# Deeper software pipelining of the pair loop across Tensor, Scalar and Vector engines, with constant loads moved to the SP queue under separate semaphores

A Trainium2 kernel in raw Bass, reviewed for correctness before it was run.

## The reference

~~~python
import numpy as np
import jax
import jax.numpy as jnp
def _softmax(x, axis=-1):
    return jax.nn.softmax(x, axis=axis)
def _gelu(x):
    return jax.nn.gelu(x, approximate=True)
def _silu(x):
    return jax.nn.silu(x)
def _sigmoid(x):
    return jax.nn.sigmoid(x)
def _layernorm(x, axis=-1, eps=1e-05):
    m = jnp.mean(x, axis=axis, keepdims=True)
    v = jnp.var(x, axis=axis, keepdims=True)
    return (x - m) / jnp.sqrt(v + eps)
def _scatter_add(tgt, idx, src, axis=0):
    return tgt.at[idx].add(src)
def _segment_sum(src, seg, n):
    return jax.ops.segment_sum(src, seg, n)
kernel_name = 'mk_rec_standalone_d1_rec_r8_7b5d07'
def setup_inputs(seed: int=0):
    np.random.seed(seed)
    _w = jnp.asarray
    def _rec_inputs():
        import jax
        import jax.numpy as jnp
        _rk = jax.random.key(seed)
        r_padded_embeddings = -0.000161372 + 0.999968 * jax.random.normal(jax.random.fold_in(_rk, 1), (512, 200, 128), jnp.float32)
        r_lengths = jax.random.randint(jax.random.fold_in(_rk, 2), (512,), 1, 200, jnp.int32)
        return (r_padded_embeddings, r_lengths)
    r_padded_embeddings, r_lengths = _rec_inputs()
    def _L0_rec_setup():
        import jax, jax.numpy as jnp
        import numpy as np
        LN_EPS = 1e-05
        key = jax.random.key(seed)
        k1, k2, k3 = jax.random.split(key, 3)
        B, L, D = (512, 200, 128)
        padded_embeddings = jax.random.normal(k1, (B, L, D), dtype=jnp.float32)
        lengths = jnp.maximum(jax.random.randint(k2, (B,), 0, L), 1).astype(jnp.int64)
        w_att = jax.random.normal(k3, (D,), dtype=jnp.float32) * (1.0 / np.sqrt(D))
        b_att = jnp.zeros((1,), dtype=jnp.float32)
        ln_gamma = jnp.ones((D,), dtype=jnp.float32)
        ln_beta = jnp.zeros((D,), dtype=jnp.float32)
        return {'padded_embeddings': padded_embeddings, 'lengths': lengths, 'w_att': w_att, 'b_att': b_att, 'ln_gamma': ln_gamma, 'ln_beta': ln_beta}
    _L0_rec_all = _L0_rec_setup()
    _L0_rec_in = {k: v for k, v in _L0_rec_all.items() if k in ('w_att', 'b_att', 'ln_gamma', 'ln_beta')}
    del _L0_rec_all
    return {'r_padded_embeddings': r_padded_embeddings, 'r_lengths': r_lengths, 'L0_rec_w_att': _L0_rec_in['w_att'], 'L0_rec_b_att': _L0_rec_in['b_att'], 'L0_rec_ln_gamma': _L0_rec_in['ln_gamma'], 'L0_rec_ln_beta': _L0_rec_in['ln_beta']}
def reference(r_padded_embeddings, r_lengths, L0_rec_w_att, L0_rec_b_att, L0_rec_ln_gamma, L0_rec_ln_beta):
    import jax
    import jax.numpy as jnp
    def _L0_rec_ref(padded_embeddings, lengths, w_att, b_att, ln_gamma, ln_beta):
        import jax, jax.numpy as jnp
        import numpy as np
        LN_EPS = 1e-05
        scores = jnp.einsum('bld,d->bl', padded_embeddings, w_att) + b_att[0]
        L = padded_embeddings.shape[1]
        mask = jnp.arange(L)[None, :] < lengths[:, None]
        scores = jnp.where(mask, scores, -jnp.inf)
        attn = jax.nn.softmax(scores, axis=-1)
        pooled = jnp.einsum('bld,bl->bd', padded_embeddings, attn)
        mu = jnp.mean(pooled, axis=-1, keepdims=True)
        var = jnp.var(pooled, axis=-1, keepdims=True)
        normed = (pooled - mu) * jax.lax.rsqrt(var + LN_EPS)
        return normed * ln_gamma + ln_beta
    y = _L0_rec_ref(r_padded_embeddings, r_lengths, L0_rec_w_att, L0_rec_b_att, L0_rec_ln_gamma, L0_rec_ln_beta)
    return y
_drawn_inputs = setup_inputs
def setup_inputs(seed=0):
    import zlib
    import numpy as np
    out = dict(_drawn_inputs(seed))
    spreads = {'L0_rec_ln_gamma': (1.0, 0.2), 'L0_rec_ln_beta': (0.0, 0.1)}
    factors = {}
    for name, (base, spread) in spreads.items():
        noise = np.random.default_rng([zlib.crc32(name.encode()), seed]).standard_normal(out[name].shape)
        drawn = base * np.exp(spread * noise) if base else spread * noise
        out[name] = jnp.asarray(drawn.astype(out[name].dtype))
    for name, factor in factors.items():
        out[name] = (out[name] * factor).astype(out[name].dtype)
    return out
~~~

## The kernel before

This version passed the check below.

~~~python
from contextlib import ExitStack
import concourse.bass as bass
from concourse import mybir
ALU = mybir.AluOpType
ACT = mybir.ActivationFunctionType
AX_X = mybir.AxisListType.X
F32 = mybir.dt.float32
I32 = mybir.dt.int32
P = 128
LN_EPS = 1e-5
MASKED = -3.0e38
def attention_pool_layernorm(nc, x, lengths, w_att, b_att, ln_gamma, ln_beta, out):
    B, L, D = x.shape
    SEGS = 8
    ROWS = L // SEGS
    TB = P // SEGS
    TILES = B // TB
    PB = 2 * TB
    GROUPS = P // PB
    SLOTS = 2 * GROUPS
    ROUNDS = TILES // SLOTS
    DVE_ROWS = 17
    POOL_ROWS = ROWS - DVE_ROWS
    assert L % SEGS == 0 and D == P and PB == 32 and TILES % SLOTS == 0
    x_tiles = x.rearrange("(t b) (s j) d -> t (b s) (j d)", b=TB, s=SEGS)
    out_rounds = out.rearrange("(g p) d -> g p d", p=P)
    len_tiles = lengths.rearrange("(t b) -> t b", b=TB)
    with ExitStack() as ctx:
        def sb(name, shape, dt=F32):
            return ctx.enter_context(nc.sbuf_tensor(name, shape, dt))
        def psum(name, shape):
            return ctx.enter_context(nc.psum_tensor(name, shape, F32))
        def sem(name):
            return ctx.enter_context(nc.semaphore(name))
        xs = [sb(f"x_slot{s}", [P, ROWS, D]) for s in range(SLOTS)]
        w_rep = sb("w_rep", [P, D])
        gamma_rep = sb("gamma_rep", [P, D])
        beta_rep = sb("beta_rep", [P, D])
        b_rep = sb("b_rep", [P, 1])
        ident = sb("ident", [P, P])
        sel = sb("sel", [P, 3 * TB])
        fold = sb("fold", [P, PB])
        len_i = sb("len_i", [TILES, TB], I32)
        len_f = sb("len_f", [TILES, TB])
        len_off = sb("len_off", [TILES, TB])
        len_end = sb("len_end", [TILES, TB])
        len_exp = sb("len_exp", [TILES, TB, SEGS])
        len_p = sb("len_p", [P, TILES])
        pos = sb("pos", [P, ROWS])
        is_pad = sb("is_pad", [P, TILES, ROWS])
        penalty = sb("penalty", [P, TILES, ROWS])
        dve_prods = sb("dve_prods", [P, 2, DVE_ROWS, D])
        prods = sb("prods", [P, 2, POOL_ROWS, D])
        scores = sb("scores", [P, 2, 2, ROWS])
        masked = sb("masked", [P, 2, 2, ROWS])
        seg_max = sb("seg_max", [P, 2, 2])
        batch_max = sb("batch_max", [2, 2, TB])
        neg_max_exp = sb("neg_max_exp", [2, 2, TB, SEGS])
        neg_max = sb("neg_max", [P, 2, 2])
        probs = sb("probs", [P, 2, 2, ROWS])
        seg_sum = sb("seg_sum", [P, 2, 2])
        weights = sb("weights", [P, 2, 2, ROWS, PB])
        partial = sb("partial", [P, 2, D])
        inv_sum = sb("inv_sum", [P, 1])
        pooled = sb("pooled", [P, ROUNDS, D])
        stats = sb("stats", [P, ROUNDS, 6])
        mean_var = sb("mean_var", [P, ROUNDS, 2])
        var_eps = sb("var_eps", [P, ROUNDS])
        std = sb("std", [P, ROUNDS])
        rstd = sb("rstd", [P, ROUNDS])
        normed = sb("normed", [P, ROUNDS, D])
        scaled = sb("scaled", [P, ROUNDS, D])
        result = sb("result", [P, ROUNDS, D])
        w_ps = psum("w_ps", [P, 512])
        len_ps = psum("len_ps", [P, 512])
        seg_max_ps = psum("seg_max_ps", [P, 512])
        neg_max_ps = psum("neg_max_ps", [P, 512])
        partial_ps = [psum(f"partial_ps{k}", [P, 512]) for k in range(2)]
        pooled_ps = psum("pooled_ps", [P, 512])
        consts_landed = sem("consts_landed")
        x_landed = [sem(f"x_landed{s}") for s in range(SLOTS)]
        tiles_summed = sem("tiles_summed")
        sel_step = sem("sel_step")
        consts_made = sem("consts_made")
        setup_dve = sem("setup_dve")
        len_exp_ready = sem("len_exp_ready")
        len_p_ready = sem("len_p_ready")
        w_ps_ready = sem("w_ps_ready")
        prods_ready = sem("prods_ready")
        dve_scores = sem("dve_scores")
        act_scores = sem("act_scores")
        masked_ready = sem("masked_ready")
        seg_max_ready = sem("seg_max_ready")
        seg_max_turned = sem("seg_max_turned")
        batch_max_ready = sem("batch_max_ready")
        neg_max_spread = sem("neg_max_spread")
        neg_max_turned = sem("neg_max_turned")
        neg_max_ready = sem("neg_max_ready")
        probs_ready = sem("probs_ready")
        weights_ready = sem("weights_ready")
        partial_copied = sem("partial_copied")
        pooled_summed = sem("pooled_summed")
        pooled_read = sem("pooled_read")
        inv_ready = sem("inv_ready")
        pooled_ready = sem("pooled_ready")
        stats_ready = sem("stats_ready")
        mean_ready = sem("mean_ready")
        var_ready = sem("var_ready")
        std_ready = sem("std_ready")
        rstd_ready = sem("rstd_ready")
        normed_ready = sem("normed_ready")
        scaled_ready = sem("scaled_ready")
        result_ready = sem("result_ready")
        out_written = sem("out_written")
        def row_vector(v):
            return v.rearrange("(o d) -> o d", o=1)
        block = ctx.enter_context(nc.Block())
        @block.sync
        def _(sp):
            def load(g, s):
                sp.dma_start(xs[s][:, :, :].rearrange("p j d -> p (j d)"),
                             x_tiles[g * SLOTS + s]).then_inc(x_landed[s], 16)
            for s in range(SLOTS):
                load(0, s)
            with sp.Fori(1, ROUNDS) as g:
                for s in range(SLOTS):
                    sp.wait_ge(tiles_summed, (g - 1) * SLOTS + s + 1)
                    load(g, s)
            for g in range(ROUNDS):
                sp.wait_ge(result_ready, g + 1)
                sp.dma_start(out_rounds[g], result[:, g, :]).then_inc(out_written, 16)
            sp.wait_ge(out_written, 16 * ROUNDS)
        @block.gpsimd
        def _(pool):
            pool.memset(ident[:, :], 1.0).then_inc(sel_step, 1)
            pool.memset(sel[:, :], 1.0).then_inc(sel_step, 1)
            pool.wait_ge(sel_step, 2)
            pool.affine_select(out=ident[:, :], in_=ident[:, :], compare_op=ALU.is_equal, fill=0.0, base=0,
                               pattern=[[-1, P]], channel_multiplier=1).then_inc(consts_made, 1)
            pool.affine_select(out=sel[:, :], in_=sel[:, :], compare_op=ALU.is_ge, fill=0.0, base=SEGS * TB,
                               pattern=[[-SEGS, 3 * TB]], channel_multiplier=1).then_inc(sel_step, 1)
            pool.wait_ge(sel_step, 3)
            pool.affine_select(out=sel[:, :], in_=sel[:, :], compare_op=ALU.is_ge, fill=0.0,
                               base=SEGS - 1 - SEGS * TB,
                               pattern=[[SEGS, 3 * TB]], channel_multiplier=-1).then_inc(consts_made, 1)
            pool.iota(pos[:, :], pattern=[[1, ROWS]], base=0, channel_multiplier=ROWS,
                      allow_small_or_imprecise_dtypes=True).then_inc(consts_made, 1)
            pool.iota(len_off[:, :], pattern=[[L, TB]], base=0, channel_multiplier=0,
                      allow_small_or_imprecise_dtypes=True).then_inc(consts_made, 1)
            pool.memset(weights[:, :, :, :, :].rearrange("p a b j c -> p (a b j c)"), 0.0).then_inc(consts_made, 1)
            def multiply(g, i, k, first):
                s = 2 * i + k
                pool.wait_ge(x_landed[s], 16 * (g + 1))
                if s == 0 and first:
                    pool.wait_ge(consts_landed, 80)
                if s >= 2 or not first:
                    pool.wait_ge(act_scores, SLOTS * g + s - 1)
                pool.tensor_tensor(prods[:, k, :, :], xs[s][:, DVE_ROWS:ROWS, :],
                                   w_rep[:, :].unsqueeze(1).to_broadcast([P, POOL_ROWS, D]),
                                   ALU.mult).then_inc(prods_ready, 1)
            def spread(n, par, first):
                if first:
                    pool.wait_ge(consts_made, 5)
                pool.wait_ge(probs_ready, n + 1)
                for k in range(2):
                    pool.tensor_tensor(
                        weights[:, par, k, :, k * TB:(k + 1) * TB],
                        probs[:, par, k, :].unsqueeze(2).to_broadcast([P, ROWS, TB]),
                        sel[:, TB:2 * TB].unsqueeze(1).to_broadcast([P, ROWS, TB]),
                        ALU.mult).then_inc(weights_ready, 1)
            def round_(g, first):
                for i in range(GROUPS):
                    multiply(g, i, 0, first)
                    multiply(g, i, 1, first)
                    if i > 0 or not first:
                        n = GROUPS * g + i - 1
                        if i >= 3 or not first:
                            pool.wait_ge(tiles_summed, 2 * (n - 1))
                        spread(n, (i - 1) % 2, first)
            round_(0, True)
            with pool.Fori(1, ROUNDS) as g:
                round_(g, False)
            pool.wait_ge(tiles_summed, 2 * (GROUPS * ROUNDS - 2))
            spread(GROUPS * ROUNDS - 1, 1, False)
        @block.scalar
        def _(act):
            act.dma_start(w_rep[:, :], row_vector(w_att).broadcast_to([P, D])).then_inc(consts_landed, 16)
            act.dma_start(len_i[:, :], len_tiles).then_inc(consts_landed, 16)
            act.dma_start(b_rep[:, :], row_vector(b_att).broadcast_to([P, 1])).then_inc(consts_landed, 16)
            act.dma_start(gamma_rep[:, :], row_vector(ln_gamma).broadcast_to([P, D])).then_inc(consts_landed, 16)
            act.dma_start(beta_rep[:, :], row_vector(ln_beta).broadcast_to([P, D])).then_inc(consts_landed, 16)
            act.wait_ge(consts_landed, 80)
            act.copy(w_ps[:, 0:D], w_rep[:, :]).then_inc(w_ps_ready, 1)
            def sum_rows(g, i, k, first, lo, hi):
                s = 2 * i + k
                if lo == 0:
                    act.wait_ge(prods_ready, SLOTS * g + s + 1)
                    if k == 0 and (i >= 2 or not first):
                        act.wait_ge(masked_ready, GROUPS * g + i - 1)
                for r in range(lo, hi):
                    done = act.activation(prods[:, k, r, :], prods[:, k, r, :], ACT.Copy,
                                          accum_out=scores[:, i % 2, k, DVE_ROWS + r:DVE_ROWS + r + 1])
                    if r == POOL_ROWS - 1:
                        done.then_inc(act_scores, 1)
            def spread_max(n, par):
                act.wait_ge(batch_max_ready, n + 1)
                act.activation(neg_max_exp[:, par, :, :],
                               batch_max[:, par, :].unsqueeze(2).to_broadcast([2, TB, SEGS]),
                               ACT.Copy, scale=-1.0).then_inc(neg_max_spread, 1)
            def exponentials(n, par):
                act.wait_ge(neg_max_turned, n + 1)
                act.copy(neg_max[:, par, :], neg_max_ps[:, 0:2]).then_inc(neg_max_ready, 1)
                act.wait_ge(neg_max_ready, n + 1)
                for k in range(2):
                    done = act.activation(probs[:, par, k, :], masked[:, par, k, :], ACT.Exp,
                                          bias=neg_max[:, par, k:k + 1], accum_out=seg_sum[:, par, k:k + 1])
                done.then_inc(probs_ready, 1)
            def copy_partial(n, par):
                act.wait_ge(tiles_summed, 2 * n + 2)
                act.copy(partial[:, par, :], partial_ps[par][:, 0:D]).then_inc(partial_copied, 1)
            half = POOL_ROWS // 2
            def round_(g, first):
                for i in range(GROUPS):
                    n = GROUPS * g + i
                    before = i > 0 or not first
                    if i >= 2 or not first:
                        copy_partial(n - 2, i % 2)
                    sum_rows(g, i, 0, first, 0, POOL_ROWS)
                    sum_rows(g, i, 1, first, 0, half)
                    if before:
                        spread_max(n - 1, (i - 1) % 2)
                    sum_rows(g, i, 1, first, half, POOL_ROWS)
                    if before:
                        exponentials(n - 1, (i - 1) % 2)
            round_(0, True)
            with act.Fori(1, ROUNDS) as g:
                round_(g, False)
            last = GROUPS * ROUNDS - 1
            copy_partial(last - 1, 0)
            spread_max(last, 1)
            exponentials(last, 1)
            for g in range(ROUNDS):
                if g == ROUNDS - 1:
                    copy_partial(last, 1)
                act.wait_ge(var_ready, g + 1)
                act.activation(std[:, g:g + 1], var_eps[:, g:g + 1], ACT.Sqrt).then_inc(std_ready, 1)
        @block.tensor
        def _(pe):
            pe.wait_ge(consts_made, 5)
            pe.wait_ge(len_exp_ready, 1)
            pe.matmul(len_ps[:, 0:TILES], len_exp[:, :, :].rearrange("t b s -> t (b s)"),
                      ident[0:TILES, 0:TILES], start=True, stop=True).then_inc(len_p_ready, 1)
            def pair(g, i, first):
                n = GROUPS * g + i
                par = i % 2
                pe.wait_ge(seg_max_ready, n + 1)
                pe.matmul(seg_max_ps[0:2, 0:P], seg_max[:, par, :], ident[:, :],
                          start=True, stop=True).then_inc(seg_max_turned, 1)
                pe.wait_ge(neg_max_spread, n + 1)
                pe.matmul(neg_max_ps[:, 0:2], neg_max_exp[:, par, :, :].rearrange("t b s -> t (b s)"),
                          ident[0:2, 0:2], start=True, stop=True).then_inc(neg_max_turned, 1)
                for m in range(2 * ROWS):
                    k, j = divmod(m, ROWS)
                    q = m % GROUPS
                    if j == 0:
                        pe.wait_ge(weights_ready, SLOTS * g + 2 * i + k + 1)
                    done = pe.matmul(partial_ps[par][PB * q:PB * (q + 1), 0:D], weights[:, par, k, j, :],
                                     xs[2 * i + k][:, j, :], start=(m < GROUPS), stop=(m >= 2 * ROWS - GROUPS))
                    if j == ROWS - 1:
                        done.then_inc(tiles_summed, 1)
                if i == 0 and not first:
                    pe.wait_ge(pooled_read, g)
                pe.wait_ge(partial_copied, n + 1)
                rows = slice(PB * i, PB * (i + 1))
                pe.matmul(pooled_ps[rows, 0:D], fold[:, :], partial[:, par, :], start=True, stop=True)
                pe.matmul(pooled_ps[rows, D:D + 1], sel[:, TB:3 * TB], seg_sum[:, par, 0:1],
                          start=True, stop=False)
                pe.matmul(pooled_ps[rows, D:D + 1], sel[:, 0:2 * TB], seg_sum[:, par, 1:2],
                          start=False, stop=True).then_inc(pooled_summed, 1)
            for i in range(GROUPS):
                pair(0, i, True)
            with pe.Fori(1, ROUNDS) as g:
                for i in range(GROUPS):
                    pair(g, i, False)
        @block.vector
        def _(dve):
            dve.wait_ge(consts_landed, 80)
            dve.wait_ge(consts_made, 5)
            dve.tensor_copy(len_f[:, :], len_i[:, :]).then_inc(setup_dve, 1)
            dve.tensor_reduce(fold[:, :], ident[:, :].rearrange("p (q c) -> p c q", q=GROUPS), AX_X,
                              ALU.add).then_inc(setup_dve, 1)
            dve.wait_ge(setup_dve, 2)
            dve.tensor_tensor(len_end[:, :], len_f[:, :], len_off[:, :], ALU.add).then_inc(setup_dve, 1)
            dve.wait_ge(setup_dve, 3)
            dve.tensor_copy(len_exp[:, :, :],
                            len_end[:, :].unsqueeze(2).to_broadcast([TILES, TB, SEGS])).then_inc(len_exp_ready, 1)
            dve.wait_ge(len_p_ready, 1)
            dve.tensor_copy(len_p[:, :], len_ps[:, 0:TILES]).then_inc(setup_dve, 1)
            dve.wait_ge(setup_dve, 4)
            dve.tensor_tensor(is_pad[:, :, :], pos[:, :].unsqueeze(1).to_broadcast([P, TILES, ROWS]),
                              len_p[:, :].unsqueeze(2).to_broadcast([P, TILES, ROWS]),
                              ALU.is_ge).then_inc(setup_dve, 1)
            dve.wait_ge(setup_dve, 5)
            dve.tensor_scalar(penalty[:, :, :], is_pad[:, :, :], MASKED, b_rep[:, 0:1],
                              ALU.mult, ALU.add).then_inc(setup_dve, 1)
            dve.wait_ge(setup_dve, 6)
            dve.wait_ge(w_ps_ready, 1)
            def score_rows(g, i, k, lo, hi, first):
                if lo == 0:
                    dve.wait_ge(x_landed[2 * i + k], 16 * (g + 1))
                    if i > 0 or not first:
                        dve.wait_ge(dve_scores, SLOTS * g + 2 * i + k - 1)
                for j in range(lo, hi):
                    done = dve.tensor_tensor_reduce(dve_prods[:, k, j, :], xs[2 * i + k][:, j, :], w_ps[:, 0:D],
                                                    1.0, 0.0, ALU.mult, ALU.add,
                                                    scores[:, i % 2, k, j:j + 1])
                    if j == DVE_ROWS - 1:
                        done.then_inc(dve_scores, 1)
            def mask(g, i, n, par):
                dve.wait_ge(dve_scores, 2 * n + 2)
                dve.wait_ge(act_scores, 2 * n + 2)
                t = SLOTS * g + 2 * i
                dve.tensor_tensor(masked[:, par, :, :], scores[:, par, :, :], penalty[:, bass.ds(t, 2), :],
                                  ALU.add).then_inc(masked_ready, 1)
            def segment_max(n, par):
                dve.wait_ge(masked_ready, n + 1)
                dve.tensor_reduce(seg_max[:, par, :], masked[:, par, :, :], AX_X, ALU.max).then_inc(seg_max_ready, 1)
            def across_segments(n, par):
                dve.wait_ge(seg_max_turned, n + 1)
                dve.tensor_reduce(batch_max[:, par, :],
                                  seg_max_ps[0:2, 0:P].rearrange("t (b s) -> t b s", s=SEGS),
                                  AX_X, ALU.max).then_inc(batch_max_ready, 1)
            def invert_sums(g):
                dve.wait_ge(pooled_summed, GROUPS * (g + 1))
                dve.reciprocal(inv_sum[:, :], pooled_ps[:, D:D + 1]).then_inc(inv_ready, 1)
            def divide(g):
                dve.wait_ge(inv_ready, g + 1)
                dve.tensor_scalar(pooled[:, bass.ds(g, 1), :].rearrange("p o d -> p (o d)"),
                                  pooled_ps[:, 0:D], inv_sum[:, 0:1], None,
                                  ALU.mult).then_inc(pooled_read, 1)
            def moments(g):
                dve.wait_ge(pooled_read, g + 1)
                dve.bn_stats(stats[:, bass.ds(g, 1), :].rearrange("p o d -> p (o d)"),
                             pooled[:, bass.ds(g, 1), :].rearrange("p o d -> p (o d)")).then_inc(stats_ready, 1)
            def round_(g, first):
                for i in range(GROUPS):
                    before = i > 0 or not first
                    n = GROUPS * g + i - 1
                    par = (i - 1) % 2
                    score_rows(g, i, 0, 0, 8, first)
                    if before:
                        if i > 0:
                            mask(g, i - 1, n, par)
                        else:
                            mask(g - 1, GROUPS - 1, n, par)
                    score_rows(g, i, 0, 8, 10, first)
                    if before:
                        segment_max(n, par)
                    score_rows(g, i, 0, 10, DVE_ROWS, first)
                    if before:
                        across_segments(n, par)
                    score_rows(g, i, 1, 0, DVE_ROWS, first)
                    if i == 1 and not first:
                        invert_sums(g - 1)
                    if i == 1 and not first:
                        divide(g - 1)
                        moments(g - 1)
            round_(0, True)
            with dve.Fori(1, ROUNDS) as g:
                round_(g, False)
            last = GROUPS * ROUNDS - 1
            mask(ROUNDS - 1, GROUPS - 1, last, 1)
            segment_max(last, 1)
            across_segments(last, 1)
            def variance(g):
                dve.wait_ge(stats_ready, g + 1)
                dve.bn_aggr(mean_var[:, g, :], stats[:, g, :]).then_inc(mean_ready, 1)
                dve.wait_ge(mean_ready, g + 1)
                dve.tensor_scalar(var_eps[:, g:g + 1], mean_var[:, g, 1:2], LN_EPS, None,
                                  ALU.add).then_inc(var_ready, 1)
            def normalise(g):
                dve.wait_ge(std_ready, g + 1)
                dve.reciprocal(rstd[:, g:g + 1], std[:, g:g + 1]).then_inc(rstd_ready, 1)
                dve.wait_ge(rstd_ready, g + 1)
                dve.tensor_scalar(normed[:, g, :], pooled[:, g, :], mean_var[:, g, 0:1], rstd[:, g:g + 1],
                                  ALU.subtract, ALU.mult).then_inc(normed_ready, 1)
                dve.wait_ge(normed_ready, g + 1)
                dve.tensor_tensor(scaled[:, g, :], normed[:, g, :], gamma_rep[:, :], ALU.mult).then_inc(scaled_ready, 1)
                dve.wait_ge(scaled_ready, g + 1)
                dve.tensor_tensor(result[:, g, :], scaled[:, g, :], beta_rep[:, :], ALU.add).then_inc(result_ready, 1)
            for g in range(ROUNDS - 1):
                variance(g)
            for g in range(ROUNDS - 1):
                normalise(g)
            g = ROUNDS - 1
            invert_sums(g)
            divide(g)
            moments(g)
            variance(g)
            normalise(g)
_INS = ['r_padded_embeddings', 'r_lengths', 'L0_rec_w_att', 'L0_rec_b_att', 'L0_rec_ln_gamma', 'L0_rec_ln_beta']
def kernel(**inputs):
    import numpy as _np
    import concourse.bacc as _bacc
    from concourse import mybir as _mybir
    from concourse.bass_utils import run_bass_kernel_spmd as _run
    nc = _bacc.Bacc("TRN2", target_bir_lowering=False, num_devices=1)
    arrays, args = {}, []
    for name in _INS:
        a = _np.ascontiguousarray(inputs[name])
        arrays[f"in_{name}_dram"] = a
        args.append(nc.dram_tensor(f"in_{name}_dram", a.shape, _mybir.dt.from_np(a.dtype), kind="ExternalInput").ap())
    B, _, D = inputs['r_padded_embeddings'].shape
    args.append(nc.dram_tensor("out_dram", (B, D), _mybir.dt.float32, kind="ExternalOutput").ap())
    attention_pool_layernorm(nc, *args)
    r = _run(nc, [arrays], core_ids=[0])
    return r.results[0]["out_dram"]
~~~

## The change

The change takes the softmax round trip (segment max, transpose, batch max, negate, transpose back, exponentials) off the critical path. The Tensor engine now runs behind by one pair for the k=0 weighted sum and by two pairs for the k=1 sum and the fold, with the two small transposes placed between those matmuls. The Scalar engine serves the previous pair's maximum at the start of each step and copies the partial sums later, and the Vector engine masks earlier and divides a round at step 2 instead of step 1. The five constant loads move to the SP queue, each with its own semaphore, so each consumer waits only for the constant it reads.

~~~diff
--- before.py
+++ after.py
@@ -20,8 +20,9 @@
     SLOTS = 2 * GROUPS
     ROUNDS = TILES // SLOTS
     DVE_ROWS = 17
     POOL_ROWS = ROWS - DVE_ROWS
+    MASK_AT = 6
     assert L % SEGS == 0 and D == P and PB == 32 and TILES % SLOTS == 0
     x_tiles = x.rearrange("(t b) (s j) d -> t (b s) (j d)", b=TB, s=SEGS)
     out_rounds = out.rearrange("(g p) d -> g p d", p=P)
     len_tiles = lengths.rearrange("(t b) -> t b", b=TB)
@@ -76,9 +77,13 @@
         seg_max_ps = psum("seg_max_ps", [P, 512])
         neg_max_ps = psum("neg_max_ps", [P, 512])
         partial_ps = [psum(f"partial_ps{k}", [P, 512]) for k in range(2)]
         pooled_ps = psum("pooled_ps", [P, 512])
-        consts_landed = sem("consts_landed")
+        w_landed = sem("w_landed")
+        len_landed = sem("len_landed")
+        b_landed = sem("b_landed")
+        gamma_landed = sem("gamma_landed")
+        beta_landed = sem("beta_landed")
         x_landed = [sem(f"x_landed{s}") for s in range(SLOTS)]
         tiles_summed = sem("tiles_summed")
         sel_step = sem("sel_step")
         consts_made = sem("consts_made")
@@ -119,10 +124,15 @@
         def _(sp):
             def load(g, s):
                 sp.dma_start(xs[s][:, :, :].rearrange("p j d -> p (j d)"),
                              x_tiles[g * SLOTS + s]).then_inc(x_landed[s], 16)
+            sp.dma_start(w_rep[:, :], row_vector(w_att).broadcast_to([P, D])).then_inc(w_landed, 16)
+            sp.dma_start(len_i[:, :], len_tiles).then_inc(len_landed, 16)
+            sp.dma_start(b_rep[:, :], row_vector(b_att).broadcast_to([P, 1])).then_inc(b_landed, 16)
             for s in range(SLOTS):
                 load(0, s)
+            sp.dma_start(gamma_rep[:, :], row_vector(ln_gamma).broadcast_to([P, D])).then_inc(gamma_landed, 16)
+            sp.dma_start(beta_rep[:, :], row_vector(ln_beta).broadcast_to([P, D])).then_inc(beta_landed, 16)
             with sp.Fori(1, ROUNDS) as g:
                 for s in range(SLOTS):
                     sp.wait_ge(tiles_summed, (g - 1) * SLOTS + s + 1)
                     load(g, s)
@@ -151,9 +161,9 @@
             def multiply(g, i, k, first):
                 s = 2 * i + k
                 pool.wait_ge(x_landed[s], 16 * (g + 1))
                 if s == 0 and first:
-                    pool.wait_ge(consts_landed, 80)
+                    pool.wait_ge(w_landed, 16)
                 if s >= 2 or not first:
                     pool.wait_ge(act_scores, SLOTS * g + s - 1)
                 pool.tensor_tensor(prods[:, k, :, :], xs[s][:, DVE_ROWS:ROWS, :],
                                    w_rep[:, :].unsqueeze(1).to_broadcast([P, POOL_ROWS, D]),
@@ -183,14 +193,9 @@
             pool.wait_ge(tiles_summed, 2 * (GROUPS * ROUNDS - 2))
             spread(GROUPS * ROUNDS - 1, 1, False)
         @block.scalar
         def _(act):
-            act.dma_start(w_rep[:, :], row_vector(w_att).broadcast_to([P, D])).then_inc(consts_landed, 16)
-            act.dma_start(len_i[:, :], len_tiles).then_inc(consts_landed, 16)
-            act.dma_start(b_rep[:, :], row_vector(b_att).broadcast_to([P, 1])).then_inc(consts_landed, 16)
-            act.dma_start(gamma_rep[:, :], row_vector(ln_gamma).broadcast_to([P, D])).then_inc(consts_landed, 16)
-            act.dma_start(beta_rep[:, :], row_vector(ln_beta).broadcast_to([P, D])).then_inc(consts_landed, 16)
-            act.wait_ge(consts_landed, 80)
+            act.wait_ge(w_landed, 16)
             act.copy(w_ps[:, 0:D], w_rep[:, :]).then_inc(w_ps_ready, 1)
             def sum_rows(g, i, k, first, lo, hi):
                 s = 2 * i + k
                 if lo == 0:
@@ -217,29 +222,28 @@
                 done.then_inc(probs_ready, 1)
             def copy_partial(n, par):
                 act.wait_ge(tiles_summed, 2 * n + 2)
                 act.copy(partial[:, par, :], partial_ps[par][:, 0:D]).then_inc(partial_copied, 1)
-            half = POOL_ROWS // 2
             def round_(g, first):
                 for i in range(GROUPS):
                     n = GROUPS * g + i
                     before = i > 0 or not first
+                    if before:
+                        spread_max(n - 1, (i - 1) % 2)
+                    sum_rows(g, i, 0, first, 0, 2)
+                    if before:
+                        exponentials(n - 1, (i - 1) % 2)
+                    sum_rows(g, i, 0, first, 2, POOL_ROWS)
                     if i >= 2 or not first:
                         copy_partial(n - 2, i % 2)
-                    sum_rows(g, i, 0, first, 0, POOL_ROWS)
-                    sum_rows(g, i, 1, first, 0, half)
-                    if before:
-                        spread_max(n - 1, (i - 1) % 2)
-                    sum_rows(g, i, 1, first, half, POOL_ROWS)
-                    if before:
-                        exponentials(n - 1, (i - 1) % 2)
+                    sum_rows(g, i, 1, first, 0, POOL_ROWS)
             round_(0, True)
             with act.Fori(1, ROUNDS) as g:
                 round_(g, False)
             last = GROUPS * ROUNDS - 1
-            copy_partial(last - 1, 0)
             spread_max(last, 1)
             exponentials(last, 1)
+            copy_partial(last - 1, 0)
             for g in range(ROUNDS):
                 if g == ROUNDS - 1:
                     copy_partial(last, 1)
                 act.wait_ge(var_ready, g + 1)
@@ -249,43 +253,70 @@
             pe.wait_ge(consts_made, 5)
             pe.wait_ge(len_exp_ready, 1)
             pe.matmul(len_ps[:, 0:TILES], len_exp[:, :, :].rearrange("t b s -> t (b s)"),
                       ident[0:TILES, 0:TILES], start=True, stop=True).then_inc(len_p_ready, 1)
-            def pair(g, i, first):
-                n = GROUPS * g + i
-                par = i % 2
+            def turn_max(n, par):
                 pe.wait_ge(seg_max_ready, n + 1)
                 pe.matmul(seg_max_ps[0:2, 0:P], seg_max[:, par, :], ident[:, :],
                           start=True, stop=True).then_inc(seg_max_turned, 1)
+            def turn_back(n, par):
                 pe.wait_ge(neg_max_spread, n + 1)
                 pe.matmul(neg_max_ps[:, 0:2], neg_max_exp[:, par, :, :].rearrange("t b s -> t (b s)"),
                           ident[0:2, 0:2], start=True, stop=True).then_inc(neg_max_turned, 1)
-                for m in range(2 * ROWS):
-                    k, j = divmod(m, ROWS)
+            def weighted_sums(n, i, k, lo, hi):
+                if lo == 0:
+                    pe.wait_ge(weights_ready, 2 * n + k + 1)
+                for j in range(lo, hi):
+                    m = k * ROWS + j
                     q = m % GROUPS
-                    if j == 0:
-                        pe.wait_ge(weights_ready, SLOTS * g + 2 * i + k + 1)
-                    done = pe.matmul(partial_ps[par][PB * q:PB * (q + 1), 0:D], weights[:, par, k, j, :],
+                    done = pe.matmul(partial_ps[i % 2][PB * q:PB * (q + 1), 0:D], weights[:, i % 2, k, j, :],
                                      xs[2 * i + k][:, j, :], start=(m < GROUPS), stop=(m >= 2 * ROWS - GROUPS))
                     if j == ROWS - 1:
                         done.then_inc(tiles_summed, 1)
-                if i == 0 and not first:
-                    pe.wait_ge(pooled_read, g)
+            def fold_groups(n, i):
                 pe.wait_ge(partial_copied, n + 1)
                 rows = slice(PB * i, PB * (i + 1))
+                par = i % 2
                 pe.matmul(pooled_ps[rows, 0:D], fold[:, :], partial[:, par, :], start=True, stop=True)
                 pe.matmul(pooled_ps[rows, D:D + 1], sel[:, TB:3 * TB], seg_sum[:, par, 0:1],
                           start=True, stop=False)
                 pe.matmul(pooled_ps[rows, D:D + 1], sel[:, 0:2 * TB], seg_sum[:, par, 1:2],
                           start=False, stop=True).then_inc(pooled_summed, 1)
-            for i in range(GROUPS):
-                pair(0, i, True)
+            half = ROWS // 2
+            def round_(g, first):
+                for i in range(GROUPS):
+                    n = GROUPS * g + i
+                    i1 = (i - 1) % GROUPS
+                    i2 = (i - 2) % GROUPS
+                    if i > 0 or not first:
+                        turn_max(n - 1, i1 % 2)
+                    if i >= 2 or not first:
+                        weighted_sums(n - 2, i2, 1, 0, half)
+                    if i > 0 or not first:
+                        turn_back(n - 1, i1 % 2)
+                    if i >= 2 or not first:
+                        weighted_sums(n - 2, i2, 1, half, ROWS)
+                    if i > 0 or not first:
+                        weighted_sums(n - 1, i1, 0, 0, ROWS)
+                    if i == 2 and not first:
+                        pe.wait_ge(pooled_read, g)
+                    if i >= 2 or not first:
+                        fold_groups(n - 2, i2)
+            round_(0, True)
             with pe.Fori(1, ROUNDS) as g:
-                for i in range(GROUPS):
-                    pair(g, i, False)
+                round_(g, False)
+            last = GROUPS * ROUNDS - 1
+            turn_max(last, 1)
+            weighted_sums(last - 1, GROUPS - 2, 1, 0, half)
+            turn_back(last, 1)
+            weighted_sums(last - 1, GROUPS - 2, 1, half, ROWS)
+            weighted_sums(last, GROUPS - 1, 0, 0, ROWS)
+            fold_groups(last - 1, GROUPS - 2)
+            weighted_sums(last, GROUPS - 1, 1, 0, ROWS)
+            fold_groups(last, GROUPS - 1)
         @block.vector
         def _(dve):
-            dve.wait_ge(consts_landed, 80)
+            dve.wait_ge(len_landed, 16)
             dve.wait_ge(consts_made, 5)
             dve.tensor_copy(len_f[:, :], len_i[:, :]).then_inc(setup_dve, 1)
             dve.tensor_reduce(fold[:, :], ident[:, :].rearrange("p (q c) -> p c q", q=GROUPS), AX_X,
                               ALU.add).then_inc(setup_dve, 1)
@@ -300,8 +331,9 @@
             dve.tensor_tensor(is_pad[:, :, :], pos[:, :].unsqueeze(1).to_broadcast([P, TILES, ROWS]),
                               len_p[:, :].unsqueeze(2).to_broadcast([P, TILES, ROWS]),
                               ALU.is_ge).then_inc(setup_dve, 1)
             dve.wait_ge(setup_dve, 5)
+            dve.wait_ge(b_landed, 16)
             dve.tensor_scalar(penalty[:, :, :], is_pad[:, :, :], MASKED, b_rep[:, 0:1],
                               ALU.mult, ALU.add).then_inc(setup_dve, 1)
             dve.wait_ge(setup_dve, 6)
             dve.wait_ge(w_ps_ready, 1)
@@ -346,24 +378,26 @@
                 for i in range(GROUPS):
                     before = i > 0 or not first
                     n = GROUPS * g + i - 1
                     par = (i - 1) % 2
-                    score_rows(g, i, 0, 0, 8, first)
+                    score_rows(g, i, 0, 0, MASK_AT, first)
                     if before:
                         if i > 0:
                             mask(g, i - 1, n, par)
                         else:
                             mask(g - 1, GROUPS - 1, n, par)
-                    score_rows(g, i, 0, 8, 10, first)
+                    score_rows(g, i, 0, MASK_AT, MASK_AT + 2, first)
                     if before:
                         segment_max(n, par)
-                    score_rows(g, i, 0, 10, DVE_ROWS, first)
+                    score_rows(g, i, 0, MASK_AT + 2, MASK_AT + 6, first)
                     if before:
                         across_segments(n, par)
-                    score_rows(g, i, 1, 0, DVE_ROWS, first)
-                    if i == 1 and not first:
+                    score_rows(g, i, 0, MASK_AT + 6, DVE_ROWS, first)
+                    score_rows(g, i, 1, 0, 10, first)
+                    if i == 2 and not first:
                         invert_sums(g - 1)
-                    if i == 1 and not first:
+                    score_rows(g, i, 1, 10, DVE_ROWS, first)
+                    if i == 2 and not first:
                         divide(g - 1)
                         moments(g - 1)
             round_(0, True)
             with dve.Fori(1, ROUNDS) as g:
@@ -389,8 +423,10 @@
                 dve.wait_ge(scaled_ready, g + 1)
                 dve.tensor_tensor(result[:, g, :], scaled[:, g, :], beta_rep[:, :], ALU.add).then_inc(result_ready, 1)
             for g in range(ROUNDS - 1):
                 variance(g)
+            dve.wait_ge(gamma_landed, 16)
+            dve.wait_ge(beta_landed, 16)
             for g in range(ROUNDS - 1):
                 normalise(g)
             g = ROUNDS - 1
             invert_sums(g)
~~~

## The check

The check is the build for the chip, then a run in the instruction-level simulator with its race detector on. The run must end, and the outputs must be finite and agree with the reference within bounds. The ways it can end:

A. it passes
B. a data race: two accesses to the same memory (SBUF, PSUM or DRAM) that nothing orders, a PSUM bank conflict among them
C. a semaphore race: a wait that different increments can meet, or an increment or clear that is not ordered with a wait and can change what the wait sees
D. deadlock or hang: instructions wait on each other for ever, whether the build finds the cycle, the simulator stops, or the run times out
E. NaN or inf turns up in an output or on the way
F. wrong values: finite, but they differ from the reference by more than the check allows
G. a read of memory that was never written or still holds another tile's data, or an access out of bounds
H. the build refuses the kernel: no space, an operand or instruction that the hardware rules do not allow, or a check of the builder such as low-precision accumulation
I. the chip stops the program with an error

## The review, before the run

Sizes: ROWS=25, TILES=32, GROUPS=4, SLOTS=8, ROUNDS=4, POOL_ROWS=8. Let N = 4g+i be the global step, 0 to 15.

**Deadlock (highest risk).** PE step N runs `turn_max(N-1)`, half of sum (N-2,1), `turn_back(N-1)`, the rest of (N-2,1), then (N-1,0) and `fold_groups(N-2)`.
- `turn_max(N-1)` needs DVE `mask(N-1)` in DVE step N. That needs `act_scores` 2N, reached at the end of ACT step N-1.
- `turn_back(N-1)` needs `spread_max(N-1)`, the first work of ACT step N.
- Sum (N-2,1) needs Pool `spread(N-2)` from Pool step N-1.
- Sum (N-1,0) needs `spread(N-1)`. That needs `exponentials(N-1)`, which ACT issues before `copy_partial(N-2)`, and `tiles_summed` 2(N-2), met in PE step N-1.
- `copy_partial(N-2)` waits for 2N-2, met by sum (N-2,1) in the same PE step, before the fold that waits on the copy.
- At step 4g+2, `pe.wait_ge(pooled_read, g)` needs `divide(g-1)`. That needs `pooled_summed` 4g, completed by the fold of pair 4g-1 in PE step 4g+1. DVE step 4g+2 needs from PE step 4g+2 only `turn_max`, which is issued before the wait.
- SP `load(g,7)` needs `tiles_summed` 8g, reached in PE step 4g+1. The slot is first used in step 4g+3.

No cycle.

**Counts.** Sums are issued (0,0),(0,1),(1,0),…, so `tiles_summed` still counts tiles in order and the unchanged SP and Pool thresholds hold. `2 * n + k + 1` equals the old `SLOTS * g + 2 * i + k + 1`. Step 15 ends with (14,0) and fold 13. The PE tail adds (14,1), (15,0), fold 14, (15,1) and fold 15, giving 32 sums and 16 folds. In the ACT tail, `copy_partial(15)` follows three square roots that need only variances 0 to 2, which DVE computes without it.

**PSUM.**
- `partial_ps`: pair N-1 restarts its bank in PE step N. The fold of N-3 in step N-1 already waited `partial_copied` N-2, so ACT has finished reading that bank.
- The accumulation left open between k=0 and k=1 shares its bank with no other group. The transposes and folds write other banks, so no start flag clears its bits; the Trainium skill's PSUM page makes that clearing per bank and quadrant.
- `start=(m < GROUPS)` still covers all four quadrants and m runs 0 to 49.
- `pooled_ps`: folds at i=0 and i=1 finish the previous round; the first fold of the new round is at i=2, behind `pooled_read`.
- `neg_max_ps`: `turn_back(N)` waits for `spread_max(N)`, which ACT issues after the copy out and after its own `neg_max_ready` wait.
- `seg_max_ps`: `turn_max(N)` waits for `segment_max(N)`, after `across_segments(N-1)`. Seven banks are used.

**SBUF reuse at parity distance two.**
- `seg_sum`: pair N-1 is read by the fold in PE step N+1. It is rewritten by `exponentials(N+1)` behind `turn_back(N+1)` in PE step N+2.
- `partial`: rewritten behind `tiles_summed` from two PE steps after the fold that read it.
- `probs`: `turn_back(N+1)` follows a wait for `spread(N)`, so `spread(N-1)` is finished.
- `weights`: `spread(n)` waits 2(n-1), both sums of n-2.
- `masked`: `mask(N+1)` waits `act_scores` 2N+4, after `exponentials(N-1)`.
- `scores`: ACT keeps its `masked_ready` wait; DVE's `segment_max` waits the mask.
- `prods` and `dve_prods` keep their waits on every lo==0 call.

**Row splits.** DVE covers 0–6–8–12–17 and 0–10–17. ACT covers 0–2–8 and 0–8. Each completion increment fires once per tile.

**Constants.** Pool and ACT wait `w_landed`; DVE waits `len_landed`, then `b_landed` before `penalty`, then gamma and beta before any `normalise`. Each semaphore has one DMA. No `consts_landed` use remains.

**Numerics, shapes.** Values, operand shapes and dtypes are unchanged; `i1` and `i2` keep the right slots and parities.

Least trust: `seg_sum` and `pooled_ps`, now read one or two steps later than before; both are closed by waits on the numbers above.

A 91%, B 3%, C 1%, D 2%, E 0.5%, F 1%, G 0.5%, H 0.8%, I 0.2%.
Forecast: A.

## The result

The version passed the check.

## Why

The run shows that this version ends, that the race detector finds nothing and that the outputs agree. The ordering below is read from the code. No run leaves a wait out, so every slip named here is not run. Steps are numbered N = 4g + i.

**ACT order against PE order.** In PE step N, `turn_back(n - 1, i1 % 2)` stands between the two halves of the k=1 sum of pair N-2. The second half carries that tile's `tiles_summed` increment. In ACT step N, `spread_max(n - 1, (i - 1) % 2)` stands first and `copy_partial(n - 2, i % 2)` stands later.
- PE's `turn_back` waits for `neg_max_spread` N, which ACT supplies first. ACT's copy then waits for `tiles_summed` 2N-2, which PE supplies after `turn_back`.
- The old ACT order had `copy_partial` first. At N=2 the copy would wait for `tiles_summed` 2. PE would reach that only after `turn_back(1)`, which waits for the `spread_max(1)` behind that copy. That is a deadlock.
- The tail has the same shape. `copy_partial(last - 1, 0)` waits for 30, which PE reaches behind `turn_back(last, 1)`. The change moves the copy behind `spread_max(last, 1)` there too.

**The `pooled_read` gate.** Folds 0, 1, 2 and 3 are issued in PE steps 2, 3, 4 and 5. DVE's `invert_sums(0)` needs `pooled_summed` 4. In PE step 6, with `if i == 2 and not first:`, all four are already out, and PE waits just ahead of fold 4.
- With the gate left at i == 0, it would stand ahead of fold 2 with two folds done. At i == 1 it would stand ahead of fold 3 with three done. PE would wait for `divide`, which needs a fold behind PE's wait: a deadlock.
- With no gate, fold 4 could write rows 0–31 of `pooled_ps` while DVE reads that bank.

**Reuse of `partial_ps`.** Pair N-1 restarts its bank in PE step N. Pair N-3 used it before. PE step N-1 ended with the fold of N-3 behind `pe.wait_ge(partial_copied, n + 1)`, so ACT had finished reading. The start also waits for `weights_ready` from `spread(N-1)`, which follows `exponentials(N-1)`, and ACT issues that after `copy_partial(N-3)`.

**An accumulation split over two steps.** `m = k * ROWS + j` runs from 0 to 49 over a pair, and `start=(m < GROUPS)` is true only for the four first matmuls, one per quadrant. The matmuls in between write other `[P, 512]` fp32 tensors, each a full bank. If the flag had been taken from `j`, the first four rows of k=1 would have discarded what k=0 had summed in those quadrants.

**Counts.** Sums are still issued in tile order, so the SP and Pool thresholds on `tiles_summed` keep their meaning. Step 15 ends with the k=0 sum of pair 14 and fold 13. The tail adds three sums and two folds, making 32 and 16. Each `sum_rows` and `score_rows` wait sits on `lo == 0`, and each increment on the last row, so the new splits repeat neither.

**`seg_sum`, read later.** The fold of pair N-1 reads it in PE step N+1. `exponentials(N+1)` rewrites it after `turn_back(N+1)`, which PE issues in step N+2, behind that fold.

**Constants.** Each new semaphore counts one DMA and is waited at 16 before the first use: `w_landed` by Pool and ACT, `len_landed` and `b_landed` by DVE, gamma and beta before the first `normalise`.

The evidence does not settle whether the kernel became faster, nor how much slack each wait has.

## On a chip

The Trainium skill's PSUM page says that two engines on one bank and quadrant raise an error and can corrupt data instead of stalling, so a chip run would test the bank ordering that the waits in the code express. Whether the deeper pipeline saves time on a chip, and how the real Exp and Sqrt tables move the result, rests on nothing shown.

## The review in hindsight

The forecast was right. The deciding step was the deadlock trace. It placed each engine's work inside a numbered step, noted that `turn_back(N-1)` needs `spread_max(N-1)`, "the first work of ACT step N", and found `pooled_read` g satisfiable because the last fold of the old round falls in PE step 4g+1. The sums and folds counted through the tail, 32 and 16, closed the other likely failure.

There are two real gaps, neither of which changes the outcome. For the ACT tail it argued only `copy_partial(15)`. The reorder that matters there is `spread_max(last, 1)` ahead of `copy_partial(last - 1, 0)`, since the old order would have closed a cycle with PE's tail. It also gave no line to the parity reuse of `seg_max`, `batch_max` and `neg_max_exp`. These are safe by the chain of `seg_max_turned`, `neg_max_spread` and `neg_max_turned` waits.

Its place of least trust, `seg_sum` and `pooled_ps`, was reasonable, though the position of `copy_partial` against `turn_back` had less room for a slip.

## What to carry to other kernels

When work of one engine is delayed by a step, list for each other engine what it waits for and what it supplies in the same step, and check that the supply stands ahead of the wait; do the same for the code after the loop. Check that a gate that protects a buffer stands behind the last write of the old contents and ahead of the first write of the new, so count which steps issue those writes. When an accumulation is split into several calls, derive the start flag from the index over the whole group, and check that matmuls in between that set start write other banks or other quadrants, since the PSUM page of the Trainium skill makes a start clear the written-bits of its whole bank in the quadrants it writes.
